# A change to a kernel

A Trainium2 kernel in raw Bass. Each change is traced through the code before it is run; then its result is given, and at the end why.

## The inputs

From the reference program:

~~~python
kernel_name = 'mk_adj_ffn_d2_adj_r2_a0d0bd'
~~~

The reference program's inputs, by name, type and shape:

~~~text
x: float32 [5000, 128]
adj: float32 [5000, 5000]
L0_gnn_h0: float32 [5000, 128]
L0_gnn_y: float32 [5000, 16]
L0_ffn_Wr: float32 [128, 8]
L0_ffn_W1s: float32 [128, 512]
L0_ffn_b1s: float32 [512]
L0_ffn_W2s: float32 [512, 128]
L0_ffn_b2s: float32 [128]
L0_ffn_W1p: float32 [8, 128, 512]
L0_ffn_b1p: float32 [8, 512]
L0_ffn_W2p: float32 [8, 512, 128]
L0_ffn_b2p: float32 [8, 128]
L1_gnn_weight: float32 [257, 128]
L1_gnn_bias: float32 [128]
L1_ffn_gate_w: float32 [128, 8]
L1_ffn_gate_b: float32 [8]
L1_ffn_W1: float32 [8, 128, 256]
L1_ffn_b1: float32 [8, 256]
L1_ffn_W2: float32 [8, 256, 128]
L1_ffn_b2: float32 [8, 128]
~~~

## The kernel

This version passes the check below. Parts that the changes do not touch are left out, as marked.

~~~python
from contextlib import ExitStack
import numpy as np
import concourse.bass as bass
from concourse import mybir
ALU = mybir.AluOpType
ACT = mybir.ActivationFunctionType
F32 = mybir.dt.float32
F32R = mybir.dt.float32r
BF16 = mybir.dt.bfloat16
AX = mybir.AxisListType
N = 5000
P = 128
D = 128
CW = 512
CH = -(-N // CW)
NB = CH * CW // P
TB = CW // P
CLS = 16
E = 8
ALPHA = 0.1
L1_EPS = 1e-12
LN_EPS = 1e-5
LB = 5
LOADS = NB // LB
LAG = 2
M_BUFS = 4
H_BUFS = 3
class Layer:
    def __init__(self, name, shared, per_expert):
        self.name = name
        self.shared = shared
        self.experts = E + shared
        self.per_expert = per_expert
        self.hidden = self.experts * per_expert
        self.up_step = [h * 36 // self.hidden for h in range(self.hidden)]
        self.add_step = [self.up_step[(e + 1) * per_expert - 1] + LAG + 1 for e in range(self.experts)]
    def down_bank(self, e):
        return e % 2
    def bank_free_count(self, chunk, e):
        same = [x for x in range(e) if self.down_bank(x) == self.down_bank(e)]
        if same:
            return chunk * self.experts + same[-1] + 1
        same = [x for x in range(self.experts) if self.down_bank(x) == self.down_bank(e)]
        return (chunk - 1) * self.experts + same[-1] + 1
def kernel_body(nc, x_t, adj_in, adj_out, h0_t, y_t, wr0, w1s, b1_0, w2s, b2_0,
                                  w1p, w2p, wg, wg_bias, gate_w, gate_b, w1_1, b1_1, w2_1, b2_1, out):
    ctx = ExitStack()
    def sb(name, shape, dt=F32):
        return ctx.enter_context(nc.sbuf_tensor(name, shape, dt))
    def psum(name):
        return ctx.enter_context(nc.psum_tensor(name, [P, CW], F32))
    def sem(name):
        return ctx.enter_context(nc.semaphore(name))
    LA, LZ = Layer("a", 1, 4), Layer("b", 0, 2)
    xres = sb("xres", [P, NB, D])
    xn = sb("xn", [P, NB, D])
    ysta = sb("ysta", [P, CH * CW], F32R)
    ymov = sb("ymov", [P, 2, CW], F32R)
    w1h = sb("w1h", [P, LA.hidden * P], F32R)
    w1l = sb("w1l", [P, LA.hidden * P], F32R)
    w2 = sb("w2", [P, LA.hidden, D])
# ... lines 62 to 65 left out
    ring = sb("ring", [P, 4, LB * CW])
    maskb = sb("maskb", [P, E, CW])
    stage = maskb[:].rearrange("p e n -> p (e n)")
# ... lines 69 to 72 left out
    mabs = sb("mabs", [P, 2, CW])
# ... lines 74 to 79 left out
    YA = E * CW
# ... lines 81 to 83 left out
    aux = sb("aux", [P, TB, D])
    xnext = sb("xnext", [P, TB, D])
# ... lines 86 to 104 left out
    first = sb("first", [P, TB, E])
    second = sb("second", [P, TB, E])
    prio = sb("prio", [P, TB, E])
    mask = sb("mask", [P, TB, E])
    red = sb("red", [P, TB])
    red2 = sb("red2", [P, TB])
    maskt = sb("maskt", [E, CW])
    sbank = [psum("s0"), psum("s1")]
    abank = psum("agg")
    ubank = [psum("u0"), psum("u1")]
    dbank = [psum("d0"), psum("d1")]
    misc = psum("misc")
    mask_dram = nc.dram_tensor("mask_scratch", [2, CH, E, CW], F32, kind="Internal").ap()
    xn_dram = nc.dram_tensor("xn_scratch", [P, NB, D], F32, kind="Internal").ap()
# ... lines 119 to 122 left out
    up_landed = sem("up_landed")
    up_high = sem("up_high")
    up_split = sem("up_split")
# ... lines 126 to 131 left out
    dve_carried, pool_carried, sp_carried = sem("dve_carried"), sem("pool_carried"), sem("sp_carried")
    setup_chain = sem("setup_chain")
    setup_rstd = sem("setup_rstd")
    xn_ready = sem("xn_ready")
    xn_written = sem("xn_written")
    xn_landed = sem("xn_landed")
    xn_last_landed = sem("xn_last_landed")
    weights2_landed = sem("weights2_landed")
    graph_weights_landed = sem("graph_weights_landed")
    ring_landed = [sem(f"ring_landed{i}") for i in range(4)]
    ring2_landed = [sem(f"ring2_landed{i}") for i in range(4)]
    out_written = sem("out_written")
    h0_landed = sem("h0_landed")
    redge_chain = sem("redge_chain")
    edges_read = sem("edges_read")
    s_made = sem("s_made")
    m_made = sem("m_made")
    abs_made = sem("abs_made")
    abs_added = sem("abs_added")
    rowsum_made = sem("rowsum_made")
    rl_chain = sem("rl_chain")
    auxf_made = sem("auxf_made")
    aux_made = sem("aux_made")
    aux_turned = sem("aux_turned")
    NAMES = ["agg_blocks",
             "aggf_made", "agg_turned", "up_made", "gelu_made", "down_made", "experts_added", "term_made",
             "mid_chain", "mid_var", "mid_rstd", "xnc_made", "xnc_turned", "xnf_made", "xnf_split", "router_made",
             "lg_made", "router_chain", "exp_made", "mask_chain", "mask_made", "mask_turned", "maskt_made",
             "mask_written", "maskb_landed", "ffn_turned", "end_chain", "end_var", "end_rstd",
             "xnext_made", "xnext_written"]
    SA = {n: sem("a_" + n) for n in NAMES}
    SZ = {n: sem("b_" + n) for n in NAMES}
    def wait(eng, s, value):
        if isinstance(value, int) and value <= 0:
            return
        eng.wait_ge(s, value)
    def carry(eng, s):
        eng.sem_inc(s, 1)
    def cols(chunk):
        return bass.ds(chunk * CW, CW)
    def blks(chunk):
        return bass.ds(chunk * TB, TB)
    def pipeline(eng, iteration):
        for k in range(3):
            iteration(k, True, k >= 1, k >= 2, False)
        with eng.Fori(3, CH) as k:
            iteration(k, True, True, True, True)
        iteration(CH, False, True, True, True)
        iteration(CH + 1, False, False, True, True)
        iteration(CH + 2, False, False, False, True)
    STEPS = NB + LAG + 1
    block = ctx.enter_context(nc.Block())
    @block.sync
    def _(sp):
        for i in range(4):
            sp.dma_start(xres[:, i * 10:(i + 1) * 10, :], x_t[:, i * 10:(i + 1) * 10, :]).then_inc(x_landed[i], 16)
        def both_loads(k, l):
            slot, at = l % 2, slice(l * LB * CW, (l + 1) * LB * CW)
            wait(sp, edges_read, k * NB + (l - 1) * LB)
            sp.dma_start(ring[:, slot, :], adj_in[k, :, at]).then_inc(ring_landed[slot], 16)
            sp.dma_start(ring[:, 2 + slot, :], adj_out[k, :, at]).then_inc(ring_landed[2 + slot], 16)
        def load_ymov(k, buf):
            wait(sp, s_made, (k - 1) * NB)
            carry(sp, sp_carried)
            wait(sp, ymov_landed, 64 * k)
            carry(sp, sp_carried)
            for dst, src in enumerate((0, 2, 1, 3)):
                sp.dma_start(ymov[32 * dst:32 * dst + 32, buf, :].bitcast(F32),
                             ysta[32 * src:32 * src + 32, cols(k)].bitcast(F32)
                             ).then_inc(ymov_landed, 16)
        both_loads(0, 0)
        both_loads(0, 1)
        sp.wait_ge(y_split, 1)
        load_ymov(0, 0)
        sp.dma_start(ffn[:], w1s).then_inc(up_landed, 16)
        sp.dma_start(maskb[:], w1p.rearrange("e d f -> d e f")).then_inc(up_landed, 16)
        sp.dma_start(w2[:, 0:LA.per_expert, :], w2s.rearrange("(k p) d -> p k d", p=P)).then_inc(weights_landed, 16)
        sp.dma_start(w2[:, LA.per_expert:, :], w2p.rearrange("e (k p) d -> p (e k) d", p=P)
                     ).then_inc(weights_landed, 16)
        for l in range(2, LOADS):
            both_loads(0, l)
        with sp.Fori(1, CH) as k:
            load_ymov(k, sp.snap(k % 2))
            for l in range(LOADS):
                both_loads(k, l)
        sp.wait_ge(edges_read, CH * NB)
        for l in range(4):
            sp.dma_start(ring[:, l, :], adj_in[0, :, l * LB * CW:(l + 1) * LB * CW]).then_inc(ring2_landed[l], 16)
        sp.wait_ge(SA["agg_blocks"], CH * NB)
        sp.wait_ge(SA["xnext_written"], 16 * (CH - 1))
        sp.dma_start(xn[:, 0:NB - TB, :], xn_dram[:, 0:NB - TB, :]).then_inc(xn_landed, 16)
        sp.wait_ge(abs_made, CH * NB)
        sp.dma_start(wgs, wg[0:2 * D, :].rearrange("(g d) o -> d g o", g=2)).then_inc(graph_weights_landed, 16)
        sp.dma_start(wedge, wg[2 * D:2 * D + 1, :].to_broadcast([P, D])).then_inc(graph_weights_landed, 16)
        sp.dma_start(wbias, wg_bias.to_broadcast([P, D])).then_inc(graph_weights_landed, 16)
        sp.wait_ge(SA["down_made"], CH * LA.hidden)
        sp.dma_start(w2[:, 0:LZ.hidden, :], w2_1.rearrange("e (k p) d -> p (e k) d", p=P)
                     ).then_inc(weights2_landed, 16)
        sp.wait_ge(SA["experts_added"], CH * LA.experts)
        sp.dma_start(stage[:, 0:LZ.hidden * P].rearrange("p (e f) -> p e f", e=E), w1_1.rearrange("e d f -> d e f")
                     ).then_inc(up_landed, 16)
        sp.wait_ge(SA["xnext_written"], 16 * CH)
        sp.dma_start(xn[:, NB - TB:, :], xn_dram[:, NB - TB:, :]).then_inc(xn_last_landed, 16)
        def z_load(k, l):
            wait(sp, SZ["agg_blocks"], k * NB + (l - 3) * LB)
            sp.dma_start(ring[:, l % 4, :], adj_in[k, :, l * LB * CW:(l + 1) * LB * CW]
                         ).then_inc(ring2_landed[l % 4], 16)
        for l in range(4, LOADS):
            z_load(0, l)
        with sp.Fori(1, CH) as k:
            for l in range(LOADS):
                z_load(k, l)
    @block.tensor
    def _(pe):
        def transposes(src, done):
            for t in range(TB):
                last = pe.transpose(misc[:, t * P:(t + 1) * P], src(t), ident[:])
            last.then_inc(done, 1)
        def up(L, S, j, hb):
            if hb == 0:
                wait(pe, S["xnf_split"], j + 1)
            wait(pe, S["gelu_made"], j * L.hidden + hb - 1)
            at, u = slice(hb * P, (hb + 1) * P), ubank[hb % 2]
            pe.matmul(u[:], w1h[:, at], xnfh[:], start=True, stop=False)
            pe.matmul(u[:], w1h[:, at], xnfl[:], start=False, stop=False)
            pe.matmul(u[:], w1l[:, at], xnfh[:], start=False, stop=True).then_inc(S["up_made"], 1)
        def down(L, S, j, hb):
            e, part = divmod(hb, L.per_expert)
            if part == 0:
                wait(pe, S["experts_added"], L.bank_free_count(j, e))
            wait(pe, S["gelu_made"], j * L.hidden + hb + 1)
            pe.matmul(dbank[L.down_bank(e)][:], w2[:, hb, :], h[:, hb % H_BUFS, :], start=part == 0,
                      stop=part == L.per_expert - 1).then_inc(S["down_made"], 1)
        def hidden_at(L, s):
            return [hb for hb in range(L.hidden) if L.up_step[hb] == s]
        def turn_ffn(L, S, j):
            wait(pe, S["experts_added"], (j + 1) * L.experts)
            transposes(lambda t: ffn[:, t * P:(t + 1) * P], S["ffn_turned"])
        def turn_mask(L, S, j):
            wait(pe, S["mask_made"], j + 1)
            for t in range(TB):
                last = pe.transpose(misc[0:E, t * P:(t + 1) * P], mask[:, t, :], ident[:])
            last.then_inc(S["mask_turned"], 1)
        def turn_norm(L, S, j):
            wait(pe, S["xnc_made"], j + 1)
            transposes(lambda t: xnc[:, t, :], S["xnc_turned"])
        def router(L, S, j, which):
            wait(pe, S["xnf_made"], j + 1)
            for t in range(TB):
                last = pe.matmul(misc[:, t * E:(t + 1) * E], xnf[:, t * P:(t + 1) * P], wr[:, which, :],
                                 start=True, stop=True)
            last.then_inc(S["router_made"], 1)
        def a_iteration(k, agg, mid, run_ffn, end):
            L, S = LA, SA
            for s in range(STEPS):
                if agg and s < NB:
# ... lines 288 to 290 left out
                    pe.matmul(sbank[s % 2][:], ysta[:, s * P:(s + 1) * P], ymov[:, k % 2, :],
                              start=True, stop=True).then_inc(s_made, 1)
                if run_ffn:
                    if isinstance(k, int) and k == 2 and s == 0:
                        pe.wait_ge(up_split, 1)
                        pe.wait_ge(weights_landed, 32)
                    for hb in hidden_at(L, s):
                        up(L, S, k - 2, hb)
                if agg and LAG <= s < NB + LAG:
                    b = s - LAG
                    if b == 0:
                        wait(pe, S["aggf_made"], k)
                    wait(pe, m_made, k * NB + b + 1)
                    pe.matmul(abank[:], xn[:, b, :], m[:, b % M_BUFS, :], start=b == 0, stop=b == NB - 1
                              ).then_inc(S["agg_blocks"], 1)
                if run_ffn:
                    for hb in hidden_at(L, s - LAG):
                        down(L, S, k - 2, hb)
                if mid and s == 0:
                    j = k - 1
                    wait(pe, abs_added, k * (NB - 1))
                    wait(pe, S["lg_made"], j)
                    for t in range(TB):
                        last = pe.matmul(misc[:, t:t + 1], absum[:, t * P:(t + 1) * P], ones[:],
                                         start=True, stop=True)
                    last.then_inc(rowsum_made, 1)
                if end and s == 1:
                    if mid:
                        wait(pe, rl_chain, 3 * (k - 1) + 1)
                    else:
                        wait(pe, S["lg_made"], k - 1 if run_ffn else k - 2)
                    turn_ffn(L, S, k - 3)
                if run_ffn and s == 3:
                    if end:
                        wait(pe, S["end_chain"], 3 * (k - 3) + 1)
                    wait(pe, rl_chain, 3 * (k - 2) + 1 if not mid else 3 * (k - 1) + 1)
                    turn_mask(L, S, k - 2)
                if mid and s == 5:
# ... lines 329 to 343 left out
        def z_iteration(k, agg, mid, run_ffn, end):
            L, S = LZ, SZ
            for s in range(STEPS):
                if run_ffn:
                    if isinstance(k, int) and k == 2 and s == 0:
                        pe.wait_ge(up_split, 2)
                        pe.wait_ge(weights2_landed, 16)
                    for hb in hidden_at(L, s):
                        up(L, S, k - 2, hb)
                if agg and s < NB:
                    b, l = s, s // LB
                    if b == 0:
                        wait(pe, S["aggf_made"], k)
                    if b % LB == 0:
                        wait(pe, ring2_landed[l % 4], 16 * (k * (LOADS // 4) + l // 4 + 1))
                    if isinstance(k, int) and k == 0 and b == NB - TB:
                        pe.wait_ge(xn_last_landed, 16)
                    pe.matmul(abank[:], xn[:, b, :], ring[:, l % 4, (b % LB) * CW:(b % LB + 1) * CW],
                              start=b == 0, stop=b == NB - 1).then_inc(S["agg_blocks"], 1)
                if run_ffn:
                    for hb in hidden_at(L, s - LAG):
                        down(L, S, k - 2, hb)
                if end and s == 1:
                    wait(pe, S["lg_made"], k - 1 if run_ffn else k - 2)
                    turn_ffn(L, S, k - 3)
                if run_ffn and s == 3:
                    wait(pe, S["lg_made"], k - 1)
                    if end:
                        wait(pe, S["xnext_made"], k - 2)
                    turn_mask(L, S, k - 2)
                if mid and s == 5:
                    j = k - 1
                    if run_ffn:
                        wait(pe, S["maskt_made"], k - 1)
                    wait(pe, aux_made, j + 1)
                    transposes(lambda t: aux[:, t, :], aux_turned)
                if mid and s == 8:
                    j = k - 1
                    wait(pe, auxf_made, j + 1)
                    wait(pe, S["aggf_made"], j + 1)
                    if isinstance(k, int) and k == 1:
                        pe.wait_ge(graph_weights_landed, 48)
                    for t in range(TB):
                        pe.matmul(misc[:, t * P:(t + 1) * P], auxf[:, t * P:(t + 1) * P], wgs[:, 0, :],
                                  start=True, stop=False)
                        last = pe.matmul(misc[:, t * P:(t + 1) * P], aggf[:, t * P:(t + 1) * P], wgs[:, 1, :],
                                         start=False, stop=True)
                    last.then_inc(S["agg_turned"], 1)
                if mid and s == 36:
                    turn_norm(L, S, k - 1)
                if mid and s == 38:
                    router(L, S, k - 1, 1)
        pe.wait_ge(xn_landed, 16)
        wait(pe, SA["xnext_made"], CH)
        pipeline(pe, z_iteration)
    @block.scalar
    def _(act):
        def gelu(L, S, j, hb, bias):
            wait(act, S["up_made"], j * L.hidden + hb + 1)
            wait(act, S["down_made"], j * L.hidden + hb + 1 - H_BUFS)
            act.activation(h[:, hb % H_BUFS, :], ubank[hb % 2][:], ACT.Gelu, bias=bias[:, hb:hb + 1]
                           ).then_inc(S["gelu_made"], 1)
        def iteration(L, S, k, agg, mid, run_ffn, bias):
            j = k - 1
            if mid:
                wait(act, S["agg_blocks"], k * NB)
                wait(act, S["agg_turned"], j)
                act.copy(aggf[:], abank[:]).then_inc(S["aggf_made"], 1)
            for s in range(STEPS):
                if run_ffn:
                    for hb in range(L.hidden):
                        if L.up_step[hb] == s:
                            gelu(L, S, k - 2, hb, bias)
                if S is SA and agg and 1 <= s <= NB:
                    b = s - 1
                    wait(act, m_made, k * NB + b + 1)
                    if b == 0:
                        wait(act, rowsum_made, k)
                    else:
                        wait(act, abs_added, k * (NB - 1) + max(b - 2, 0))
                    act.activation(mabs[:, b % 2, :] if b else absum[:], m[:, b % M_BUFS, :], ACT.Abs
                                   ).then_inc(abs_made, 1)
                if run_ffn and s == 2:
                    wait(act, S["mask_turned"], k - 1)
                    wait(act, S["mask_written"], 16 * (k - 2))
                    act.copy(maskt[:], misc[0:E, :]).then_inc(S["maskt_made"], 1)
                if mid and S is SZ and s == 5:
                    wait(act, aux_turned, j + 1)
                    wait(act, S["agg_turned"], j)
                    wait(act, abs_made, CH * NB)
                    act.copy(auxf, misc[:]).then_inc(auxf_made, 1)
                if mid and s == 37:
                    wait(act, S["xnc_turned"], j + 1)
                    if run_ffn:
                        wait(act, S["up_made"], (k - 1) * L.hidden)
                    act.copy(xnfh[:], misc[:])
                    act.copy(xnf[:], misc[:]).then_inc(S["xnf_made"], 1)
                if mid and s == 41:
                    wait(act, S["lg_made"], j + 1)
                    wait(act, S["mask_made"], j)
                    act.activation(ex[:], lg[:], ACT.Exp).then_inc(S["exp_made"], 1)
        act.wait_ge(yraw_zeroed, 1)
        for g in range(4):
            rows = slice(32 * g, 32 * g + CLS)
            act.dma_start(stage[rows, 0:YA], y_t[:, 0:YA]).then_inc(yraw_landed, 16)
            act.dma_start(hflat[rows, 0:CH * CW - YA], y_t[:, YA:]).then_inc(yraw_landed, 16)
        act.wait_ge(yraw_landed, 16 * 8)
        act.copy(ysta[:, 0:YA], stage)
        act.copy(ysta[:, YA:], hflat[:, 0:CH * CW - YA]).then_inc(y_high, 1)
        act.wait_ge(small_landed, 16 * 7)
        act.wait_ge(up_landed, 32)
        F = LA.per_expert * P
        act.copy(w1h[:, 0:F], ffn[:])
        act.copy(w1h[:, F:], stage).then_inc(up_high, 1)
        pipeline(act, lambda k, agg, mid, run_ffn, end: iteration(LA, SA, k, agg, mid, run_ffn, b1))
        act.wait_ge(up_landed, 48)
        act.copy(w1h[:, 0:LZ.hidden * P], stage[:, 0:LZ.hidden * P]).then_inc(up_high, 1)
        pipeline(act, lambda k, agg, mid, run_ffn, end: iteration(LZ, SZ, k, agg, mid, run_ffn, b1z))
    @block.vector
    def _(dve):
        def norm(stat_at, src, dst, chain, base, var_ready, var_count, rstd_ready, rstd_count, n, done, done_inc):
            carry(dve, dve_carried)
            for t in range(n):
                last = dve.bn_stats(stats[:, stat_at + t, :], src(t))
            last.then_inc(chain, 1)
            dve.wait_ge(chain, base + 1)
            carry(dve, dve_carried)
            for t in range(n):
                last = dve.bn_aggr(mv[:, stat_at + t, :], stats[:, stat_at + t, :])
            last.then_inc(chain, 1)
            dve.wait_ge(chain, base + 2)
            dve.tensor_scalar(vareps[:, stat_at:stat_at + n], mv[:, stat_at:stat_at + n, 1], LN_EPS, None, ALU.add
                              ).then_inc(var_ready, 1)
            dve.wait_ge(rstd_ready, rstd_count)
            for t in range(n):
                last = dve.tensor_scalar(dst(t), src(t), mv[:, stat_at + t, 0:1], rstd[:, stat_at + t:stat_at + t + 1],
                                         ALU.subtract, ALU.mult)
            last.then_inc(done, done_inc)
        def norm_low(S, j):
            wait(dve, S["xnf_made"], j + 1)
            split_low(xnfl[:], xnf[:], xnfh[:]).then_inc(S["xnf_split"], 1)
        def router_logits(S, j, biased):
            wait(dve, S["router_made"], j + 1)
            wait(dve, S["exp_made"], j)
            v = misc[:, 0:TB * E].rearrange("p (t e) -> p t e", t=TB)
            if biased:
                dve.tensor_tensor(lg[:], v, gateb[:], ALU.add).then_inc(S["router_chain"], 1)
            else:
                dve.tensor_copy(lg[:], v).then_inc(S["router_chain"], 1)
            wait(dve, S["router_chain"], 2 * j + 1)
            dve.tensor_reduce(red2[:], lg[:], AX.X, ALU.max).then_inc(S["router_chain"], 1)
            wait(dve, S["router_chain"], 2 * j + 2)
            dve.tensor_tensor(lg[:], lg[:], spread(red2), ALU.subtract).then_inc(S["lg_made"], 1)
        def spread(r):
            return r[:].unsqueeze(2).to_broadcast([P, TB, E])
        TOP_STEPS = 15
        def top_two(S, j, over_all):
            count = [0]
            def step(ins):
                count[0] += 1
                ins.then_inc(S["mask_chain"], 1)
                dve.wait_ge(S["mask_chain"], TOP_STEPS * j + count[0])
            def one_hot(dst, src):
                step(dve.tensor_reduce(red[:], src[:], AX.X, ALU.max))
                step(dve.tensor_tensor(rank[:], src[:], spread(red), ALU.is_equal))
                step(dve.tensor_tensor(rank[:], rank[:], prio[:], ALU.mult))
                step(dve.tensor_reduce(red[:], rank[:], AX.X, ALU.max))
                step(dve.tensor_tensor(dst[:], rank[:], spread(red), ALU.is_equal))
            wait(dve, S["exp_made"], j + 1)
            wait(dve, S["mask_turned"], j)
            one_hot(first, ex)
            step(dve.scalar_tensor_tensor(ex2[:], first[:], -2.0, ex[:], ALU.mult, ALU.add))
            one_hot(second, ex2)
            step(dve.tensor_tensor(second[:], first[:], second[:], ALU.add))
            step(dve.tensor_tensor(second[:], second[:], ex[:], ALU.mult))
            step(dve.tensor_reduce(red[:], (ex if over_all else second)[:], AX.X, ALU.add))
            step(dve.reciprocal(red2[:], red[:]))
            assert count[0] == TOP_STEPS
            dve.tensor_tensor(mask[:], second[:], spread(red2), ALU.mult).then_inc(S["mask_made"], 1)
        def add_expert(L, S, j, e, bias):
            wait(dve, S["down_made"], j * L.hidden + (e + 1) * L.per_expert)
            d = dbank[L.down_bank(e)]
            if e == 0:
# ... lines 527 to 542 left out
        def split_low(low, raw, high):
            return dve.tensor_tensor(low, raw, high.bitcast(F32), ALU.subtract)
# ... lines 545 to 569 left out
        F = LA.per_expert * P
# ... lines 571 to 574 left out
        def a_iteration(k, agg, mid, run_ffn, end):
            L, S = LA, SA
            for s in range(STEPS):
                if agg and s < NB:
# ... lines 579 to 584 left out
                    dve.tensor_tensor(m[:, s % M_BUFS, :], sbank[s % 2][:],
                                      ring[:, l % 2, (s % LB) * CW:(s % LB + 1) * CW], ALU.mult).then_inc(m_made, 1)
                if agg and 1 <= s <= NB:
                    b = s - 1
                    l = b // LB
                    piece = slice((b % LB) * CW, (b % LB + 1) * CW)
                    if b % LB == 0:
                        wait(dve, ring_landed[2 + l % 2], 16 * (k * (LOADS // 2) + l // 2 + 1))
                    if b == 0:
                        wait(dve, redge_chain, k + 1)
# ... lines 595 to 611 left out
                if end and s == 3:
# ... lines 613 to 616 left out
                    wait(dve, S["end_chain"], 3 * j + 1)
                    wait(dve, S["xnext_written"], 16 * j)
                    norm(TB, lambda t: xres[:, bass.ds(j * TB + t, 1), :].rearrange("p o d -> p (o d)"),
                         lambda t: xnext[:, t, :], S["end_chain"], 3 * j + 1, S["end_var"], j + 1, S["end_rstd"], j + 1,
                         TB, S["xnext_made"], 1)
                if mid and s == 7:
# ... lines 623 to 629 left out
                    for t in range(TB):
                        row = xres[:, bass.ds(j * TB + t, 1), :].rearrange("p o d -> p (o d)")
                        last = dve.scalar_tensor_tensor(row, misc[:, t * P:(t + 1) * P], rinv[:, t:t + 1], row,
                                                        ALU.mult, ALU.add)
                    last.then_inc(S["mid_chain"], 1)
                    wait(dve, S["mid_chain"], 4 * j + 2)
                    wait(dve, S["xnc_turned"], j)
# ... lines 637 to 643 left out
                if mid and s == 40:
                    router_logits(S, k - 1, False)
        pipeline(dve, a_iteration)
        def z_iteration(k, agg, mid, run_ffn, end):
            L, S = LZ, SZ
            for s in range(STEPS):
                if run_ffn and s == 1:
                    top_two(S, k - 2, True)
                if end and s == 3:
                    j = k - 3
                    wait(dve, S["ffn_turned"], j + 1)
                    wait(dve, S["xnext_written"], 16 * j)
                    dve.tensor_tensor(xnext[:], xres[:, blks(j), :], misc[:].rearrange("p (t d) -> p t d", t=TB),
                                      ALU.add).then_inc(S["xnext_made"], 1)
                if mid and s == 9:
                    j = k - 1
                    xs = xres[:, blks(j), :]
                    wait(dve, S["agg_turned"], j + 1)
                    dve.tensor_tensor(xs, xs, misc[:].rearrange("p (t d) -> p t d", t=TB), ALU.add
                                      ).then_inc(S["mid_chain"], 1)
                    wait(dve, S["mid_chain"], 5 * j + 1)
                    if isinstance(k, int) and k == 1:
                        dve.wait_ge(graph_weights_landed, 48)
                    dve.tensor_tensor(xs, xs, wbias.unsqueeze(1).to_broadcast([P, TB, D]), ALU.add
                                      ).then_inc(S["mid_chain"], 1)
                    wait(dve, S["mid_chain"], 5 * j + 2)
                    for t in range(TB):
                        row = xres[:, bass.ds(j * TB + t, 1), :].rearrange("p o d -> p (o d)")
                        last = dve.scalar_tensor_tensor(row, wedge, redge[:, bass.ds(j * TB + t, 1)], row,
                                                        ALU.mult, ALU.add)
                    last.then_inc(S["mid_chain"], 1)
                    wait(dve, S["mid_chain"], 5 * j + 3)
                    wait(dve, S["xnc_turned"], j)
                    norm(0, lambda t: xres[:, bass.ds(j * TB + t, 1), :].rearrange("p o d -> p (o d)"),
                         lambda t: xnc[:, t, :], S["mid_chain"], 5 * j + 3, S["mid_var"], j + 1, S["mid_rstd"], j + 1,
                         TB, S["xnc_made"], 1)
                if run_ffn and s in L.add_step:
                    add_expert(L, S, k - 2, L.add_step.index(s), b2z)
                if mid and s == 38:
                    norm_low(S, k - 1)
                if mid and s == 40:
                    router_logits(S, k - 1, True)
        dve.wait_ge(up_high, 2)
        dve.wait_ge(up_landed, 48)
        split_low(w1l[:, 0:LZ.hidden * P], stage[:, 0:LZ.hidden * P], w1h[:, 0:LZ.hidden * P]).then_inc(up_split, 1)
        pipeline(dve, z_iteration)
    @block.gpsimd
    def _(pool):
        pool.memset(mhalf[:], -0.5)
        pool.memset(ones[:], 1.0)
        pool.iota(prio[:], [[0, TB], [-1, E]], base=E, channel_multiplier=0, allow_small_or_imprecise_dtypes=True)
# ... lines 695 to 707 left out
        pool.tensor_tensor(rstd[:], vareps[:], mhalf[:], ALU.pow).then_inc(setup_rstd, 1)
        def power(at, var_ready, done, count):
            wait(pool, var_ready, count)
            pool.tensor_tensor(rstd[:, at:at + TB], vareps[:, at:at + TB], mhalf[:, 0:TB], ALU.pow).then_inc(done, 1)
        def write_mask(S, j, which):
            wait(pool, S["maskt_made"], j + 1)
            carry(pool, pool_carried)
            pool.dma_start(mask_dram[which, bass.ds(j, 1)].rearrange("o e n -> (o e) n"), maskt[:]
                           ).then_inc(S["mask_written"], 16)
        def spread_mask(L, S, j, which):
            wait(pool, S["mask_written"], 16 * (j + 1))
            wait(pool, S["experts_added"], L.experts * j)
            carry(pool, pool_carried)
            pool.dma_start(maskb[:].rearrange("p e n -> p (e n)"),
                           mask_dram[which, bass.ds(j, 1)].rearrange("o e n -> o (e n)").to_broadcast([P, E * CW])
                           ).then_inc(S["maskb_landed"], 16)
        def a_iteration(k, agg, mid, run_ffn, end):
            for s in range(STEPS):
                if agg and 3 <= s < NB + 2:
                    b = s - 2
                    wait(pool, abs_made, k * NB + b + 1)
                    wait(pool, abs_added, k * (NB - 1) + b - 1)
                    pool.tensor_tensor(absum[:], mabs[:, b % 2, :], absum[:], ALU.add).then_inc(abs_added, 1)
                if end and s == 3:
                    power(TB, SA["end_var"], SA["end_rstd"], k - 2)
                if run_ffn and s == 4:
                    write_mask(SA, k - 2, 0)
                if end and s == 5:
                    wait(pool, SA["xnext_made"], k - 2)
                    carry(pool, pool_carried)
                    pool.dma_start(xn_dram[:, blks(k - 3), :], xnext[:]).then_inc(SA["xnext_written"], 16)
                if run_ffn and s == 6:
                    spread_mask(LA, SA, k - 2, 0)
                if mid and s == 8:
                    power(0, SA["mid_var"], SA["mid_rstd"], k)
                if agg and s == 10:
                    wait(pool, SA["mid_chain"], 4 * (k - 1) + 1)
                    carry(pool, pool_carried)
                    pool.dma_start(aux[:], h0_t[:, blks(k), :]).then_inc(h0_landed, 16)
        pipeline(pool, a_iteration)
        def z_iteration(k, agg, mid, run_ffn, end):
            if end:
                wait(pool, SZ["xnext_made"], k - 2)
                carry(pool, pool_carried)
                pool.dma_start(out[:, blks(k - 3), :], xnext[:]).then_inc(SZ["xnext_written"], 16)
            if run_ffn:
                write_mask(SZ, k - 2, 1)
                spread_mask(LZ, SZ, k - 2, 1)
            if mid:
                if isinstance(k, int) and k == 1:
                    pool.wait_ge(xn_last_landed, 16)
                    pool.wait_ge(xn_landed, 16)
                wait(pool, aux_turned, k - 1)
                pool.tensor_copy(aux[:], xn[:, blks(k - 1), :]).then_inc(aux_made, 1)
                power(0, SZ["mid_var"], SZ["mid_rstd"], k)
        pool.wait_ge(SA["mid_chain"], 4 * CH)
        pipeline(pool, z_iteration)
        pool.wait_ge(SZ["xnext_written"], 16 * CH)
    ctx.close()
def kernel(**inputs):
    import concourse.bacc as _bacc
    from concourse import mybir as _mybir
    from concourse.bass_utils import run_bass_kernel_spmd as _run
    a = {k: np.asarray(v) for k, v in inputs.items()}
    pad = CH * CW
    def rows(v):
        full = np.zeros((pad, v.shape[1]), v.dtype)
        full[:N] = v
        return np.ascontiguousarray(full.reshape(NB, P, -1).transpose(1, 0, 2))
    def columns(v):
        full = np.zeros((pad, pad), v.dtype)
        full[:N, :N] = v
        return np.ascontiguousarray(full.reshape(NB, P, CH, CW).transpose(2, 1, 0, 3).reshape(CH, P, NB * CW))
    y_pad = np.zeros((CLS, pad), a["L0_gnn_y"].dtype)
    y_pad[:, :N] = a["L0_gnn_y"].T
    def per_partition(*parts):
        return np.ascontiguousarray(np.concatenate([v.reshape(-1, P) for v in parts]).T)
    arrays = {
# ... lines 786 to 800 left out
        "gate_b": np.tile(a["L1_ffn_gate_b"], TB).reshape(1, -1),
# ... lines 802 to 808 left out
    for name, v in arrays.items():
        feed[f"in_{name}"] = np.ascontiguousarray(v)
        args.append(nc.dram_tensor(f"in_{name}", v.shape, _mybir.dt.from_np(v.dtype), kind="ExternalInput").ap())
    args.append(nc.dram_tensor("out_x", [P, NB, D], _mybir.dt.float32, kind="ExternalOutput").ap())
# ... lines 813 to 817 left out
~~~

## The check

Each version is built for the chip and then run in the instruction-level simulator with its race detector on. The run must end, and the outputs must be finite and agree with the reference within bounds. A version can fail by a data race, a semaphore race, a deadlock, NaN or inf, wrong values, a read of memory that it has not written, or a refusal by the build. The simulator fills memory that was never written with NaN and refuses most reads of bytes that still belong to an earlier tile.

## Change 1, to the kernel above

~~~diff
--- before.py
+++ after.py
@@ -24,16 +24,18 @@
 LOADS = NB // LB
 LAG = 2
 M_BUFS = 4
+ADJ_BUFS = 4
 H_BUFS = 3
 class Layer:
-    def __init__(self, name, shared, per_expert):
+    def __init__(self, name, shared, per_expert, down_lag):
         self.name = name
         self.shared = shared
         self.experts = E + shared
         self.per_expert = per_expert
         self.hidden = self.experts * per_expert
+        self.down_lag = down_lag
         self.up_step = [h * 36 // self.hidden for h in range(self.hidden)]
-        self.add_step = [self.up_step[(e + 1) * per_expert - 1] + LAG + 1 for e in range(self.experts)]
+        self.add_step = [self.up_step[(e + 1) * per_expert - 1] + down_lag + 1 for e in range(self.experts)]
     def down_bank(self, e):
         return e % 2
     def bank_free_count(self, chunk, e):
@@ -45,13 +47,17 @@
 def kernel_body(nc, x_t, adj_in, adj_out, h0_t, y_t, wr0, w1s, b1_0, w2s, b2_0,
                                   w1p, w2p, wg, wg_bias, gate_w, gate_b, w1_1, b1_1, w2_1, b2_1, out):
     ctx = ExitStack()
+    place = {}
     def sb(name, shape, dt=F32):
+        place[name] = nc.sbuf_base
         return ctx.enter_context(nc.sbuf_tensor(name, shape, dt))
+    def over(name, shape, old):
+        return nc.alloc_sbuf_tensor_at(name, shape, F32R, offset=place[old])
     def psum(name):
         return ctx.enter_context(nc.psum_tensor(name, [P, CW], F32))
     def sem(name):
         return ctx.enter_context(nc.semaphore(name))
-    LA, LZ = Layer("a", 1, 4), Layer("b", 0, 2)
+    LA, LZ = Layer("a", 1, 4, 2), Layer("b", 0, 2, 3)
     xres = sb("xres", [P, NB, D])
     xn = sb("xn", [P, NB, D])
     ysta = sb("ysta", [P, CH * CW], F32R)
@@ -109,6 +115,16 @@
     red = sb("red", [P, TB])
     red2 = sb("red2", [P, TB])
     maskt = sb("maskt", [E, CW])
+    WZ = LZ.hidden * P
+    xnh = ysta[:].rearrange("p (b d) -> p b d", b=NB)
+    def xnl(b):
+        t, at = ((w1h, WZ + b * D) if b < NB // 2 else (w1l, WZ + (b - NB // 2) * D))
+        return t[:, at:at + D]
+    adj_parts = over("adj_parts", [P, 2, ADJ_BUFS, CW], "w2")
+    w2_parts = over("w2_parts", [P, 2, WZ], "xn")
+    w2h, w2l = w2_parts[:, 0, :], w2_parts[:, 1, :]
+    hh = nc.alloc_sbuf_tensor_at("hh", [P, 2, CW], F32R, offset=place["xn"] + 2 * WZ * 4)
+    hl = over("hl", [P, 2, CW], "mabs")
     sbank = [psum("s0"), psum("s1")]
     abank = psum("agg")
     ubank = [psum("u0"), psum("u1")]
@@ -136,6 +152,11 @@
     xn_written = sem("xn_written")
     xn_landed = sem("xn_landed")
     xn_last_landed = sem("xn_last_landed")
+    xn_high, xn_low = sem("xn_high"), sem("xn_low")
+    adj_high, adj_low = sem("adj_high"), sem("adj_low")
+    h_high, h_low = sem("h_high"), sem("h_low")
+    w2_high, w2_split = sem("w2_high"), sem("w2_split")
+    aux_landed = sem("aux_landed")
     weights2_landed = sem("weights2_landed")
     graph_weights_landed = sem("graph_weights_landed")
     ring_landed = [sem(f"ring_landed{i}") for i in range(4)]
@@ -151,7 +172,6 @@
     rowsum_made = sem("rowsum_made")
     rl_chain = sem("rl_chain")
     auxf_made = sem("auxf_made")
-    aux_made = sem("aux_made")
     aux_turned = sem("aux_turned")
     NAMES = ["agg_blocks",
              "aggf_made", "agg_turned", "up_made", "gelu_made", "down_made", "experts_added", "term_made",
@@ -224,16 +244,15 @@
         sp.dma_start(wgs, wg[0:2 * D, :].rearrange("(g d) o -> d g o", g=2)).then_inc(graph_weights_landed, 16)
         sp.dma_start(wedge, wg[2 * D:2 * D + 1, :].to_broadcast([P, D])).then_inc(graph_weights_landed, 16)
         sp.dma_start(wbias, wg_bias.to_broadcast([P, D])).then_inc(graph_weights_landed, 16)
-        sp.wait_ge(SA["down_made"], CH * LA.hidden)
-        sp.dma_start(w2[:, 0:LZ.hidden, :], w2_1.rearrange("e (k p) d -> p (e k) d", p=P)
-                     ).then_inc(weights2_landed, 16)
         sp.wait_ge(SA["experts_added"], CH * LA.experts)
-        sp.dma_start(stage[:, 0:LZ.hidden * P].rearrange("p (e f) -> p e f", e=E), w1_1.rearrange("e d f -> d e f")
+        sp.dma_start(stage[:, 0:WZ].rearrange("p (e f) -> p e f", e=E), w1_1.rearrange("e d f -> d e f")
                      ).then_inc(up_landed, 16)
+        sp.dma_start(stage[:, WZ:2 * WZ].rearrange("p (k d) -> p k d", d=D),
+                     w2_1.rearrange("e (k p) d -> p (e k) d", p=P)).then_inc(weights2_landed, 16)
         sp.wait_ge(SA["xnext_written"], 16 * CH)
         sp.dma_start(xn[:, NB - TB:, :], xn_dram[:, NB - TB:, :]).then_inc(xn_last_landed, 16)
         def z_load(k, l):
-            wait(sp, SZ["agg_blocks"], k * NB + (l - 3) * LB)
+            wait(sp, adj_low, k * NB + (l - 3) * LB)
             sp.dma_start(ring[:, l % 4, :], adj_in[k, :, l * LB * CW:(l + 1) * LB * CW]
                          ).then_inc(ring2_landed[l % 4], 16)
         for l in range(4, LOADS):
@@ -257,11 +276,17 @@
             pe.matmul(u[:], w1l[:, at], xnfh[:], start=False, stop=True).then_inc(S["up_made"], 1)
         def down(L, S, j, hb):
             e, part = divmod(hb, L.per_expert)
-            if part == 0:
+            d, at, first, last = dbank[L.down_bank(e)], slice(hb * D, (hb + 1) * D), part == 0, part == L.per_expert - 1
+            if first:
                 wait(pe, S["experts_added"], L.bank_free_count(j, e))
+            if L is LZ:
+                wait(pe, h_low, j * L.hidden + hb + 1)
+                pe.matmul(d[:], w2h[:, at], hh[:, hb % 2, :], start=first, stop=False)
+                pe.matmul(d[:], w2h[:, at], hl[:, hb % 2, :], start=False, stop=False)
+                pe.matmul(d[:], w2l[:, at], hh[:, hb % 2, :], start=False, stop=last).then_inc(S["down_made"], 1)
+                return
             wait(pe, S["gelu_made"], j * L.hidden + hb + 1)
-            pe.matmul(dbank[L.down_bank(e)][:], w2[:, hb, :], h[:, hb % H_BUFS, :], start=part == 0,
-                      stop=part == L.per_expert - 1).then_inc(S["down_made"], 1)
+            pe.matmul(d[:], w2[:, hb, :], h[:, hb % H_BUFS, :], start=first, stop=last).then_inc(S["down_made"], 1)
         def hidden_at(L, s):
             return [hb for hb in range(L.hidden) if L.up_step[hb] == s]
         def turn_ffn(L, S, j):
@@ -304,7 +329,7 @@
                     pe.matmul(abank[:], xn[:, b, :], m[:, b % M_BUFS, :], start=b == 0, stop=b == NB - 1
                               ).then_inc(S["agg_blocks"], 1)
                 if run_ffn:
-                    for hb in hidden_at(L, s - LAG):
+                    for hb in hidden_at(L, s - L.down_lag):
                         down(L, S, k - 2, hb)
                 if mid and s == 0:
                     j = k - 1
@@ -347,21 +372,22 @@
                 if run_ffn:
                     if isinstance(k, int) and k == 2 and s == 0:
                         pe.wait_ge(up_split, 2)
-                        pe.wait_ge(weights2_landed, 16)
+                        pe.wait_ge(w2_split, 1)
                     for hb in hidden_at(L, s):
                         up(L, S, k - 2, hb)
-                if agg and s < NB:
-                    b, l = s, s // LB
+                if agg and LAG <= s < NB + LAG:
+                    b = s - LAG
                     if b == 0:
                         wait(pe, S["aggf_made"], k)
-                    if b % LB == 0:
-                        wait(pe, ring2_landed[l % 4], 16 * (k * (LOADS // 4) + l // 4 + 1))
-                    if isinstance(k, int) and k == 0 and b == NB - TB:
-                        pe.wait_ge(xn_last_landed, 16)
-                    pe.matmul(abank[:], xn[:, b, :], ring[:, l % 4, (b % LB) * CW:(b % LB + 1) * CW],
-                              start=b == 0, stop=b == NB - 1).then_inc(S["agg_blocks"], 1)
+                    if isinstance(k, int) and k == 0 and b % TB == 0:
+                        pe.wait_ge(xn_low, b // TB + 1)
+                    wait(pe, adj_low, k * NB + b + 1)
+                    hi, lo = adj_parts[:, 0, b % ADJ_BUFS, :], adj_parts[:, 1, b % ADJ_BUFS, :]
+                    pe.matmul(abank[:], xnh[:, b, :], hi, start=b == 0, stop=False)
+                    pe.matmul(abank[:], xnh[:, b, :], lo, start=False, stop=False)
+                    pe.matmul(abank[:], xnl(b), hi, start=False, stop=b == NB - 1).then_inc(S["agg_blocks"], 1)
                 if run_ffn:
-                    for hb in hidden_at(L, s - LAG):
+                    for hb in hidden_at(L, s - L.down_lag):
                         down(L, S, k - 2, hb)
                 if end and s == 1:
                     wait(pe, S["lg_made"], k - 1 if run_ffn else k - 2)
@@ -375,7 +401,7 @@
                     j = k - 1
                     if run_ffn:
                         wait(pe, S["maskt_made"], k - 1)
-                    wait(pe, aux_made, j + 1)
+                    wait(pe, aux_landed, 16 * (j + 1))
                     transposes(lambda t: aux[:, t, :], aux_turned)
                 if mid and s == 8:
                     j = k - 1
@@ -393,14 +419,13 @@
                     turn_norm(L, S, k - 1)
                 if mid and s == 38:
                     router(L, S, k - 1, 1)
-        pe.wait_ge(xn_landed, 16)
         wait(pe, SA["xnext_made"], CH)
         pipeline(pe, z_iteration)
     @block.scalar
     def _(act):
         def gelu(L, S, j, hb, bias):
             wait(act, S["up_made"], j * L.hidden + hb + 1)
-            wait(act, S["down_made"], j * L.hidden + hb + 1 - H_BUFS)
+            wait(act, h_low if L is LZ else S["down_made"], j * L.hidden + hb + 1 - H_BUFS)
             act.activation(h[:, hb % H_BUFS, :], ubank[hb % 2][:], ACT.Gelu, bias=bias[:, hb:hb + 1]
                            ).then_inc(S["gelu_made"], 1)
         def iteration(L, S, k, agg, mid, run_ffn, bias):
@@ -410,8 +435,30 @@
                 wait(act, S["agg_turned"], j)
                 act.copy(aggf[:], abank[:]).then_inc(S["aggf_made"], 1)
             for s in range(STEPS):
+                if L is LZ and agg and s < NB:
+                    if isinstance(k, int) and k == 0 and s % TB == 0:
+                        c = s // TB
+                        act.wait_ge(xn_last_landed if c == CH - 1 else xn_landed, 16)
+                        act.copy(xnh[:, c * TB:(c + 1) * TB, :], xn[:, c * TB:(c + 1) * TB, :]).then_inc(xn_high, 1)
+                    l = s // LB
+                    if s % LB == 0:
+                        wait(act, ring2_landed[l % 4], 16 * (k * (LOADS // 4) + l // 4 + 1))
+                    wait(act, S["agg_blocks"], k * NB + s + 1 - ADJ_BUFS)
+                    act.copy(adj_parts[:, 0, s % ADJ_BUFS, :], ring[:, l % 4, (s % LB) * CW:(s % LB + 1) * CW]
+                             ).then_inc(adj_high, 1)
+                if L is LZ and isinstance(k, int) and k == 1 and s == 20:
+                    act.wait_ge(up_landed, 48)
+                    act.copy(w1h[:, 0:WZ], stage[:, 0:WZ]).then_inc(up_high, 1)
+                    act.wait_ge(weights2_landed, 16)
+                    act.wait_ge(xn_low, CH)
+                    act.copy(w2h, stage[:, WZ:2 * WZ]).then_inc(w2_high, 1)
                 if run_ffn:
                     for hb in range(L.hidden):
+                        if L is LZ and L.up_step[hb] == s - 1:
+                            n = (k - 2) * L.hidden + hb
+                            wait(act, S["gelu_made"], n + 1)
+                            wait(act, S["down_made"], n - 1)
+                            act.copy(hh[:, hb % 2, :], h[:, hb % H_BUFS, :]).then_inc(h_high, 1)
                         if L.up_step[hb] == s:
                             gelu(L, S, k - 2, hb, bias)
                 if S is SA and agg and 1 <= s <= NB:
@@ -456,8 +503,8 @@
         act.copy(w1h[:, 0:F], ffn[:])
         act.copy(w1h[:, F:], stage).then_inc(up_high, 1)
         pipeline(act, lambda k, agg, mid, run_ffn, end: iteration(LA, SA, k, agg, mid, run_ffn, b1))
-        act.wait_ge(up_landed, 48)
-        act.copy(w1h[:, 0:LZ.hidden * P], stage[:, 0:LZ.hidden * P]).then_inc(up_high, 1)
+        act.wait_ge(SA["down_made"], CH * LA.hidden)
+        act.wait_ge(s_made, CH * NB)
         pipeline(act, lambda k, agg, mid, run_ffn, end: iteration(LZ, SZ, k, agg, mid, run_ffn, b1z))
     @block.vector
     def _(dve):
@@ -647,6 +694,27 @@
         def z_iteration(k, agg, mid, run_ffn, end):
             L, S = LZ, SZ
             for s in range(STEPS):
+                if agg and s < NB:
+                    if isinstance(k, int) and k == 0 and s % TB == 0:
+                        c = s // TB
+                        dve.wait_ge(xn_high, c + 1)
+                        dve.wait_ge(xn_last_landed if c == CH - 1 else xn_landed, 16)
+                        for b in range(c * TB, (c + 1) * TB):
+                            last = split_low(xnl(b), xn[:, b, :], xnh[:, b, :])
+                        last.then_inc(xn_low, 1)
+                    l = s // LB
+                    if s % LB == 0:
+                        wait(dve, ring2_landed[l % 4], 16 * (k * (LOADS // 4) + l // 4 + 1))
+                    wait(dve, adj_high, k * NB + s + 1)
+                    split_low(adj_parts[:, 1, s % ADJ_BUFS, :], ring[:, l % 4, (s % LB) * CW:(s % LB + 1) * CW],
+                              adj_parts[:, 0, s % ADJ_BUFS, :]).then_inc(adj_low, 1)
+                if isinstance(k, int) and k == 1 and s == 20:
+                    dve.wait_ge(up_high, 2)
+                    dve.wait_ge(up_landed, 48)
+                    split_low(w1l[:, 0:WZ], stage[:, 0:WZ], w1h[:, 0:WZ]).then_inc(up_split, 1)
+                    dve.wait_ge(w2_high, 1)
+                    dve.wait_ge(weights2_landed, 16)
+                    split_low(w2l, stage[:, WZ:2 * WZ], w2h).then_inc(w2_split, 1)
                 if run_ffn and s == 1:
                     top_two(S, k - 2, True)
                 if end and s == 3:
@@ -683,9 +751,6 @@
                     norm_low(S, k - 1)
                 if mid and s == 40:
                     router_logits(S, k - 1, True)
-        dve.wait_ge(up_high, 2)
-        dve.wait_ge(up_landed, 48)
-        split_low(w1l[:, 0:LZ.hidden * P], stage[:, 0:LZ.hidden * P], w1h[:, 0:LZ.hidden * P]).then_inc(up_split, 1)
         pipeline(dve, z_iteration)
     @block.gpsimd
     def _(pool):
@@ -746,21 +811,30 @@
                     pool.dma_start(aux[:], h0_t[:, blks(k), :]).then_inc(h0_landed, 16)
         pipeline(pool, a_iteration)
         def z_iteration(k, agg, mid, run_ffn, end):
-            if end:
-                wait(pool, SZ["xnext_made"], k - 2)
-                carry(pool, pool_carried)
-                pool.dma_start(out[:, blks(k - 3), :], xnext[:]).then_inc(SZ["xnext_written"], 16)
-            if run_ffn:
-                write_mask(SZ, k - 2, 1)
-                spread_mask(LZ, SZ, k - 2, 1)
-            if mid:
-                if isinstance(k, int) and k == 1:
-                    pool.wait_ge(xn_last_landed, 16)
-                    pool.wait_ge(xn_landed, 16)
-                wait(pool, aux_turned, k - 1)
-                pool.tensor_copy(aux[:], xn[:, blks(k - 1), :]).then_inc(aux_made, 1)
-                power(0, SZ["mid_var"], SZ["mid_rstd"], k)
+            for s in range(STEPS):
+                if mid and s == 3:
+                    wait(pool, aux_turned, k - 1)
+                    carry(pool, pool_carried)
+                    pool.dma_start(aux[:], xn_dram[:, blks(k - 1), :]).then_inc(aux_landed, 16)
+                if end and s == 4:
+                    wait(pool, SZ["xnext_made"], k - 2)
+                    carry(pool, pool_carried)
+                    pool.dma_start(out[:, blks(k - 3), :], xnext[:]).then_inc(SZ["xnext_written"], 16)
+                if run_ffn and s == 4:
+                    write_mask(SZ, k - 2, 1)
+                if run_ffn and s == 6:
+                    spread_mask(LZ, SZ, k - 2, 1)
+                if run_ffn:
+                    for hb in range(LZ.hidden):
+                        if LZ.up_step[hb] == s - 2:
+                            n = (k - 2) * LZ.hidden + hb
+                            wait(pool, h_high, n + 1)
+                            pool.tensor_tensor(hl[:, hb % 2, :], h[:, hb % H_BUFS, :], hh[:, hb % 2, :].bitcast(F32),
+                                               ALU.subtract).then_inc(h_low, 1)
+                if mid and s == 10:
+                    power(0, SZ["mid_var"], SZ["mid_rstd"], k)
         pool.wait_ge(SA["mid_chain"], 4 * CH)
+        pool.wait_ge(SA["xnext_written"], 16 * CH)
         pipeline(pool, z_iteration)
         pool.wait_ge(SZ["xnext_written"], 16 * CH)
     ctx.close()
~~~

### Trace

1. Hunks in order.
 - `Layer` gains `down_lag`; `add_step` uses it (LA 2, LZ 3).
 - `place`/`over` put new tensors at old addresses: `adj_parts` on `w2`, `w2_parts` and `hh` on `xn`, `hl` on `mabs`; `xnh` views `ysta`, and `xnl` uses the tails of `w1h`/`w1l`.
 - New semaphores appear for the high/low splits; `aux_made` becomes `aux_landed`.
 - Sync: `w2_1` goes to `stage[:, WZ:2*WZ]`; `z_load` is released by `adj_low`.
 - PE: `down` for LZ and the Z aggregation become three matmuls; the aggregation lags by 2 steps.
 - ACT: Z makes `xnh`, `adj_parts` high, `w1h`, `w2h` and `hh` inside the step loop.
 - DVE: Z makes `xnl`, `adj_parts` low, `w1l` and `w2l` inside the step loop, at its top.
 - Pool: Z gets a step loop, `aux` is loaded from `xn_dram`, and Pool makes `hl`.

2. Sizes of the overlays. `w2` is 36·128·4 = 18432 B per partition; `adj_parts` is 2·4·512·4 = 16384 B, so it fits. `xn` is 40·128·4 = 20480 B; `w2_parts` takes 2·2048·4 = 16384 and `hh` 4096, exactly 20480. `hl` is 4096 B, as is `mabs`. `xnl` for b = 19 ends at 2048 + 20·128 = 4608, the width of `w1h`; the same holds in `w1l`. `xnh` has 40·128 = 5120 columns, as `ysta` has. No overlay overruns.

3. Are the old contents of the overlays still in use? ACT waits `SA["down_made"]` at 360 and `s_made` at 400 before its Z loop. That covers `w2`, the up weights and PE's reads of `ysta`. DVE's first `xnl` write waits `xn_high`, which follows those waits. `w2h` waits `xn_low` at CH = 10, so DVE has finished reading `xn`; `hh` comes later on ACT, and `w2l` waits `w2_high`. Pool no longer reads `xn`: its `aux` load comes from `xn_dram` after `SA["xnext_written"]` reaches 160. These close.

4. Ring release: `z_load` waits `adj_low` at `k * NB + (l - 3) * LB`. For k = 1, l = 0 that is 25: blocks 20 to 24 of chunk 0, which sat in slot 0 as l = 4, have been split. DVE's wait on `adj_high` puts ACT's read of the ring before the increment. The slots agree.

5. `adj_parts` slots: at step s ACT waits `agg_blocks` at k·40 + s − 3, so block s − 4 is consumed before slot s % 4 is rewritten. DVE writes the low part after `adj_high`, so it inherits that order. PE reads after `adj_low`.

6. `h`, `hh`, `hl`: LZ's up steps are 0, 2, 4, 6, 9, …, 33. ACT makes `hh` one step later, Pool `hl` two later, PE's down three later. `hh` for n waits `down_made` at n − 1, which frees the slot of n − 2. `gelu` waits `h_low` at n − 2, which frees `h` of n − 3. These slots are guarded.

7. Now the waits around the new step loops. ACT and DVE formerly ran the head of a Z iteration without being tied to the aggregation; now every step on both carries an adjacency split. Can an old wait at a low step stand in front of a split that another engine needs? For k = 0 there is no FFN or end work. For k = 1, `mid` runs: PE step 5 waits `aux_landed`, set by Pool step 3, whose `aux_turned` wait at 0 is skipped. No loop shows.

8. k = 2: `run_ffn` is true, `end` false. ACT step 2 does its adj copy, then `wait(act, S["mask_turned"], k - 1)`, value 1. PE gives it at step 3 in `turn_mask`. Before that PE needs agg block 1 (`adj_low` 82, from step 1 of ACT and DVE) and down hb 0 at step 3 (`h_low` 1: Pool step 2, fed by ACT's `hh` copy at step 1). `turn_mask` needs `mask_made` 1, from DVE's `top_two` at step 1. DVE then waits at step 2 or 3 for nothing PE's step 3 needs. PE turns the mask and ACT goes on. k = 2 passes this point.

9. k = 3, first trip of the Fori: agg, mid, run_ffn and end are all true. PE at step 3 runs
 `wait(pe, S["lg_made"], k - 1)`, then `if end: wait(pe, S["xnext_made"], k - 2)`, then `turn_mask`. So `mask_turned` = 2 needs `xnext_made` ≥ 1 first.

10. Who increments `xnext_made` to 1? Only DVE's `if end and s == 3:` block with j = 0, in iteration k = 3. The new block stands above it in the same step: `if agg and s < NB:` with `wait(dve, adj_high, k * NB + s + 1)`, which is 120 + 4 = 124 at s = 3.

11. Who increments `adj_high` to 124? ACT's copy at step 3 of k = 3. Steps 0, 1 and 2 give 121, 122, 123. Between the step 2 copy and the step 3 copy stands ACT's `if run_ffn and s == 2:` block with `wait(act, S["mask_turned"], k - 1)`, value 2. The count is 1, from k = 2.

12. Is there another source or a reordering that opens this? `mask_turned` is incremented only by `turn_mask`, `xnext_made` in SZ only by that DVE block, and `adj_high` only by that ACT copy. Each wait is in its own engine's instruction stream, ahead of the increment the next engine needs, and ACT and DVE are strict FIFO in the Trainium skill's account of the queues. ACT step 2 waits for PE step 3, PE step 3 waits for DVE step 3, DVE step 3 waits for ACT step 3. The loop is closed on every schedule.

13. Why the earlier form escaped: DVE's Z loop had no adjacency work before its step 3 addition, so `xnext_made` depended only on `ffn_turned` and `xnext_written`. `ffn_turned` still arrives (PE step 1), so that wait is not the one that holds DVE.

14. Remaining places, briefly. `stage` is overwritten by `spread_mask` only after `maskt_made`, which follows `mask_made` from DVE after its k = 1, s = 20 splits; ACT's own reads of `stage` precede its `maskt` copy. The `up_high`/`up_split`/`w2_split` chain at k = 1, step 20 runs forward from ACT to DVE to PE at k = 2. The new Pool subtract works on SBUF only. No earlier fault is visible in printed lines; `a_iteration`, `add_expert` and `kernel` are partly left out and do not bear on this loop.

15. Weighing: the overlays and slot counts hold, while the three-engine cycle at Z iteration k = 3 is certain and met before any Z output is finished. The forecast is that the run stops there with ACT at `mask_turned` ≥ 2, PE at `xnext_made` ≥ 1 and DVE at `adj_high` ≥ 124.

Verdict before the run: it deadlocks (chance of passing: 3 in 100).

### Result

The version deadlocked.

~~~text
DeadlockException: Deadlock detected!
simulate(): machine quiescent with 6 timeline(s) still parked — deadlock:
  Core 0: PE waits for DVE, DVE waits for ACT, ACT waits for PE.
  The program has branches, so an instruction said to be still to come may never run.
  Core 0: PE is stuck at I-2989 (EventSemaphore, just before kernel.py:298): b_xnext_made (Sem216) is 0 and must be >= 1. DVE I-8557 (TensorTensor, kernel.py:724) would add 1, but comes 3 instructions after I-8550, where DVE is stuck; 3 more instructions would add to it.
  Core 0: DVE is stuck at I-8550 (TensorTensor, kernel.py:591): adj_high (Sem127) is 123 and must be >= 124. ACT I-5400 (TensorCopy, kernel.py:447) adds 1 on each pass of its loop, and ACT is stuck in that loop at I-5431; 39 more instructions would add to it.
  Core 0: ACT is stuck at I-5431 (EventSemaphore, just before kernel.py:476): b_mask_turned (Sem208) is 1 and must be >= 2. PE I-2993 (Matmult, kernel.py:298) would add 1, but comes 4 instructions after I-2989, where PE is stuck; 2 more instructions would add to it.
  Core 0: SP is stuck at I-10149 (FusedRegOps, just before kernel.py:256): adj_low (Sem128) is 123 and must be >= 125. DVE I-8469 (TensorTensor, kernel.py:591) adds 1 on each pass of its loop, and DVE is stuck in that loop at I-8550; 39 more instructions would add to it.
  Core 0: PL is stuck at I-9930 (EventSemaphore, just before kernel.py:822): b_xnext_made (Sem216) is 0 and must be >= 1. DVE I-8557 (TensorTensor, kernel.py:724) would add 1, but comes 3 instructions after I-8550, where DVE is stuck; 3 more instructions would add to it.
~~~

## Trying a fix

Steps 9 to 12 found it: ACT lacks `b_mask_turned` 2 (has 1), PE lacks `b_xnext_made` 1 (has 0), DVE lacks `adj_high` 124 (has 123). The repair must put ACT's step 3 adjacency copy before its mask wait; moving that block alone keeps every split.

~~~diff
--- before.py
+++ after.py
@@ -471,5 +471,5 @@
                     act.activation(mabs[:, b % 2, :] if b else absum[:], m[:, b % M_BUFS, :], ACT.Abs
                                    ).then_inc(abs_made, 1)
-                if run_ffn and s == 2:
+                if run_ffn and s == (3 if L is LZ else 2):
                     wait(act, S["mask_turned"], k - 1)
                     wait(act, S["mask_written"], 16 * (k - 2))
~~~

ACT now raises `adj_high` to 124 before waiting for `mask_turned`, so DVE makes `xnext`, PE turns the mask and ACT copies it. PE step 5 and Pool step 4 need `maskt_made` only afterwards, and Pool's second `hl` feeds PE's step 5 `down`. Slots and counts stay the same. Iterations from 3 on and the tail have not run yet, so a hidden race or value fault is the remaining risk; a pass is likely. Chance of passing: 88 in 100.

The patched version passed the check.

The pass confirms that the Z pipeline runs through its tail with ACT's mask copy at step 3; the patched version was not run on a chip. It cures the cycle; in Z the copy to `maskt` now stands one step later. The first try's "must put ACT's step 3 adjacency copy before its mask wait" is false: DVE's `if end and s == 3:` block could stand above the split with `wait(dve, adj_high, k * NB + s + 1)` instead (by the code, not run). Its "Iterations from 3 on and the tail have not run yet" is false for the head of iteration 3: ACT had reached step 2 there, and PE and DVE step 3.

## Why change 1 failed

The deciding rule is from the code: a cycle is closed when each wait precedes, in its own engine's stream, the increment that another engine of the cycle waits for, and nothing else gives that increment. ACT's step 2 wait and PE's wait also stand in the passing kernel. There DVE reached its step 3 addition without any wait on an ACT adjacency copy. A chip would hang too by that code (not run).

The trace in hindsight. The forecast was right, and steps 9 to 12 decided it.

Step 7, "every step on both carries an adjacency split", is false: `if agg and s < NB` gives steps 0 to 39 of 43. Its claim that ACT formerly ran the head of a Z iteration "without being tied to the aggregation" is false too: with `mid`, ACT opened with `wait(act, S["agg_blocks"], k * NB)`, for the chunk before.

Step 13, "`xnext_made` depended only on `ffn_turned` and `xnext_written`", is false: `top_two` at step 1 stands ahead on DVE, waiting for `exp_made` 2 and `mask_turned` 1 at `k = 3`.

Step 2's "No overlay overruns" recounts in sizes, but its start addresses rest on a guess that `nc.sbuf_base` before allocation is the tensor's address. The patched version keeps that placement and the waits of steps 3 to 6 and passes, so the check found no fault in them.

To carry over. When per-step work coupling two engines is added to existing step loops, recheck every older wait in those loops, in each kind of trip, for an increment that now lies behind the new coupling on another engine. Here the first trip with all flags true showed it.
